# A change to a kernel

A Trainium2 kernel in Tile for eight cores. Each change is traced through the code before it is run; then its result is given, and at the end why.

## The inputs

From the reference program:

~~~python
kernel_name = 'mk_xattn_ffn_d1_seqx_r8_e41e6f'
~~~

The reference program's inputs, by name, type and shape, before any split over the cores:

~~~text
x: bfloat16 [32, 64, 256]
ctx_2048: bfloat16 [32, 64, 256]
L0_ffn_gate_kernel: bfloat16 [256, 8]
L0_ffn_w0_kernel: bfloat16 [8, 256, 512]
L0_ffn_w1_kernel: bfloat16 [8, 256, 512]
L0_ffn_wo_kernel: bfloat16 [8, 512, 256]
~~~

## The kernel

This version passes the check below.

~~~python
import numpy as np
from concourse import mybir, bass
ACT = mybir.ActivationFunctionType
ALU = mybir.AluOpType
AX = mybir.AxisListType
BF = mybir.dt.bfloat16
F32 = mybir.dt.float32
I32 = mybir.dt.int32
NE, D, M = 8, 256, 512
NT, NH, C = 2, 16, 64
NWARM = 6
SAFE = 60.0
def input_shard_spec():
    m = ("core_a", "core_b", "hbm")
    return {"x": (m, None, None), "ctx_2048": (m, None, None)}
def _consts():
    p = np.arange(128)
    ident = np.eye(128)
    tri = (p[:, None] < p[None, :]).astype(np.float32) - 256.0 * np.eye(128)
    hm = (p[:, None] // 8 == np.arange(NH)[None, :]).astype(np.float32)
    iota = np.broadcast_to(np.arange(C) - 256.0, (128, C))
    ones = np.full((128, 128), 1.0 / D)
    blk = (p[:, None] // 8 == p[None, :] // 8).astype(np.float32)
    low = np.broadcast_to(np.tril(np.ones((NE, NE)), -1).reshape(1, -1), (128, NE * NE))
    return hm, np.concatenate([ident, tri, iota, ones, blk, low], axis=1)
def kernel(tc, ins, outs):
    nc = tc.nc
    x, ctx = ins["x"], ins["ctx_2048"]
    gate, w0, w1, wo = (ins["L0_ffn_" + n + "_kernel"] for n in ("gate", "w0", "w1", "wo"))
    out = outs[0]
    import ml_dtypes
    hm_np, k_np = _consts()
    kd = nc.inline_tensor(k_np.astype(ml_dtypes.bfloat16), name="kconst")
    hd = nc.inline_tensor(hm_np.astype(np.float32), name="kheads")
    KW = k_np.shape[1]
    ENG = mybir.EngineType
    with tc.tile_pool(name="cst", bufs=1) as cst, tc.tile_pool(name="wts", bufs=1) as wts, \
            tc.tile_pool(name="act", bufs=1) as act, tc.tile_pool(name="pt", bufs=4) as ptp, \
            tc.tile_pool(name="ps", bufs=3, space=bass.MemoryType.PSUM) as ps, \
            tc.tile_pool(name="po", bufs=1, space=bass.MemoryType.PSUM) as po, \
            tc.tile_pool(name="pm", bufs=1, space=bass.MemoryType.PSUM) as pm:
        xs = act.tile([128, NT, 256], BF, name="xs")
        cs = act.tile([128, NT, 256], BF, name="cs")
        kc = cst.tile([128, KW], BF, name="kc")
        hm = cst.tile([128, NH], F32, name="hm")
        gb = wts.tile([128, 2, NE], BF, name="gb")
        xv = x[:, :, :].flatten_outer_dims().rearrange("(t p) d -> p t d", t=NT)
        cv = ctx[:, :, :].flatten_outer_dims().rearrange("(t p) d -> p t d", t=NT)
        nc.sync.dma_start(out=xs[:, 0], in_=xv[:, 0])
        nc.scalar.dma_start(out=cs[:], in_=cv)
        nc.sync.dma_start(out=hm[:], in_=hd[:, :])
        nc.sync.dma_start(out=xs[:, 1], in_=xv[:, 1])
        nc.sync.dma_start(out=kc[:], in_=kd[:, :])
        nc.sync.dma_start(out=gb[:], in_=gate[:, :].rearrange("(k p) e -> p k e", p=128))
        ident, tri = kc[:, 0:128], kc[:, 128:256]
        iota, ones, blk = kc[:, 256:256 + C], kc[:, 256 + C:384 + C], kc[:, 384 + C:512 + C]
        low = kc[:, 512 + C:512 + C + NE * NE].rearrange("p (a b) -> p a b", a=NE)
        w0s, w1s, wos = [], [], []
        wall = [wts.tile([128, NE * 1024], BF, name=f"wall{i}") for i in range(3)]
        for e in range(NE):
            a, b, c = (w[:, e * 1024:(e + 1) * 1024].rearrange("p (k m) -> p k m", k=k)
                       for w, k in zip(wall, (2, 2, 4)))
            nc.sync.dma_start(out=a, in_=w0[e].rearrange("(k p) m -> p k m", p=128))
            nc.sync.dma_start(out=b, in_=w1[e].rearrange("(k p) m -> p k m", p=128))
            nc.sync.dma_start(out=c, in_=wo[e].rearrange("(k p) d -> p k d", p=128))
            w0s.append(a), w1s.append(b), wos.append(c)
        warm = cst.tile([128, 512], BF, name="warm")
        e0 = cst.tile([128, 2], F32, name="e0")
        eps = cst.tile([128, 1], F32, name="eps")
        q = act.tile([128, NT, 256], BF, name="q")
        kma = [act.tile([128, NH * 256], BF, name=f"km{t}") for t in range(NT)]
        kms = [[kma[t][:, h * 256:(h + 1) * 256] for h in range(NH)] for t in range(NT)]
        vTa = act.tile([128, NT, 2, NH, 9], BF, name="vT")
        vT = [vTa[:, t] for t in range(NT)]
        xT = [act.tile([128, 2, 128], BF, name=f"xT{t}") for t in range(NT)]
        gh = wts.tile([128, 2, NE], BF, name="gh")
        gl = wts.tile([128, 2, NE], BF, name="gl")
        mv = [act.tile([128, 2], F32, name=f"mv{t}") for t in range(NT)]
        rs = [act.tile([128, 1], F32, name=f"rs{t}") for t in range(NT)]
        xg = [[act.tile([128, NE, C], BF, name=f"xg{t}{c}") for c in range(2)] for t in range(NT)]
        DT = [act.tile([128, 4, 128], BF, name=f"DT{t}") for t in range(NT)]
        mine = [act.tile([128, 256], BF, name=f"mine{t}") for t in range(3)]
        every = [act.tile([128, 8, 256], BF, name=f"every{t}") for t in range(3)]
        V, A, G, PE = nc.vector, nc.scalar, nc.gpsimd, nc.tensor
        def stats(src, dst, tag):
            st = act.tile([128, 6], F32, name="st" + tag)
            V.bn_stats(st[:], src)
            yield
            V.bn_aggr(dst, st[:])
        def rsqrt_steps(dst, var, tag):
            v = act.tile([128, 1], F32, name="v" + tag)
            y = act.tile([128, 1], F32, name="y" + tag)
            z = act.tile([128, 1], F32, name="z" + tag)
            a = act.tile([128, 1], F32, name="a" + tag)
            b = act.tile([128, 1], F32, name="b" + tag)
            V.tensor_scalar(v[:], var, 1e-5, 256.0, ALU.add, ALU.mult)
            yield
            V.tensor_scalar(y[:].bitcast(I32), v[:].bitcast(I32), -0.5, float(0x5F3759DF), ALU.mult, ALU.add)
            yield
            V.scalar_tensor_tensor(a[:], y[:], v[:], y[:], ALU.mult, ALU.mult)
            yield
            V.scalar_tensor_tensor(z[:], a[:], -3.0, y[:], ALU.add, ALU.mult)
            yield
            V.scalar_tensor_tensor(b[:], z[:], v[:], z[:], ALU.mult, ALU.mult)
            yield
            V.scalar_tensor_tensor(dst, b[:], -12.0, z[:], ALU.add, ALU.mult)
        def mkq(t):
            V.tensor_scalar(q[:, t], xs[:, t], mv[t][:, 0:1], rs[t][:], ALU.subtract, ALU.mult)
        def mkkm(t, h, eng=V):
            eng.tensor_scalar_mul(kms[t][h], cs[:, t, :], hm[:, h:h + 1])
        def mkT(src, tag):
            tp = (pm if tag == "m" else po).tile([128, NT, 2, 128], BF, name="tp", tag=tag)
            for t in range(NT):
                for c in range(2):
                    PE.transpose(tp[:, t, c, :], src[:, t, c * 128:(c + 1) * 128], ident)
            return tp
        def cpv(tp, t):
            V.tensor_copy(vT[t][:, :, :, 0:8], tp[:, t].rearrange("p c (h e) -> p c h e", e=8))
        def mkgate():
            gm = pm.tile([128, NE], F32, name="gm", tag="m")
            gf = wts.tile([128, 2, NE], F32, name="gf")
            for c in range(2):
                PE.matmul(gm[:], ones, gb[:, c, :], start=c == 0, stop=c == 1)
            V.tensor_tensor(gf[:], gb[:], gm[:].unsqueeze(1).broadcast_to([128, 2, NE]), ALU.subtract)
            V.tensor_copy(gh[:], gf[:])
            V.tensor_tensor(gl[:], gf[:], gh[:], ALU.subtract)
        class Chain:
            def __init__(self, t, ops):
                self.t, self.ops = t, ops
            def norm(self):
                t, ops = self.t, self.ops
                rc = act.tile([128, 2, NH], F32, name=f"rc{t}")
                on = act.tile([128, 2, NH, 8], BF, name=f"on{t}")
                V.reciprocal(rc[:], ops[:, :, :, 8])
                V.tensor_tensor(on[:], ops[:, :, :, 0:8],
                                rc[:].unsqueeze(3).broadcast_to([128, 2, NH, 8]), ALU.mult)
                self.onf = on[:].rearrange("p c h e -> p c (h e)")
            def resid(self):
                t = self.t
                tgt = pm.tile([128, 256], F32, name="xps", tag="m")
                for mc in range(2):
                    o = tgt[:, mc * 128:(mc + 1) * 128]
                    PE.matmul(o, xT[t][:, mc], ident, start=mc == 0, stop=False, skip_group_check=True)
                    PE.matmul(o, self.onf[:, mc], ident, start=False, stop=True, skip_group_check=True)
                self.x1 = tgt[:]
                if t == 0:
                    x1 = act.tile([128, 256], F32, name="x1")
                    V.tensor_copy(x1[:], tgt[:])
                    self.x1 = x1[:]
            def small(self, shape, dt, name):
                if self.t == 0:
                    return pm.tile(shape, dt, name=name, tag="m")
                return po.tile(shape, dt, name=name, tag="o")
            def logit(self):
                t = self.t
                self.lg = self.small([128, NE], F32, "lg")
                k = 0
                for src in (xT[t][:], self.onf):
                    for c in range(2):
                        for g in (gh, gl):
                            PE.matmul(self.lg[:], src[:, c, :], g[:, c, :], start=k == 0, stop=k == 7)
                            k += 1
            def top2(self):
                t = self.t
                self.L = act.tile([128, NE], F32, name=f"L{t}")
                self.mx = act.tile([128, 8], F32, name=f"mx{t}")
                self.mask = act.tile([128, NE], BF, name=f"mask{t}")
                self.mv2 = act.tile([128, 2], F32, name=f"mv2{t}")
                self.rs2 = act.tile([128, 1], F32, name=f"rs2{t}")
                sg = stats(self.x1, self.mv2[:], f"h{t}")
                next(sg)
                V.tensor_copy(self.L[:], self.lg[:])
                next(sg, None)
                V.max(self.mx[:], self.L[:])
                self.rq = rsqrt_steps(self.rs2[:], self.mv2[:, 1:2], f"h{t}")
                next(self.rq)
                V.tensor_scalar(self.mask[:], self.L[:], self.mx[:, 1:2], None, ALU.is_ge)
                next(self.rq)
            def rank(self):
                self.pp = self.small([128, NE], F32, "pp")
                PE.matmul(self.pp[:], tri, self.mask[:], start=True, stop=True)
            def onehot(self):
                t = self.t
                next(self.rq)
                self.Dm = act.tile([128, NE, C], BF, name=f"D{t}")
                V.scalar_tensor_tensor(self.Dm[:], iota.unsqueeze(1).broadcast_to([128, NE, C]), 0.0,
                                       self.pp[:].unsqueeze(2).broadcast_to([128, NE, C]),
                                       ALU.add, ALU.is_equal, accum_out=placed[:, t:t + 1])
                next(self.rq)
            def xhat(self):
                t = self.t
                next(self.rq)
                next(self.rq, None)
                self.xh = act.tile([128, 256], BF, name=f"xh{t}")
                V.tensor_scalar(self.xh[:], self.x1, self.mv2[:, 0:1], self.rs2[:], ALU.subtract, ALU.mult)
                self.dd = act.tile([128, 1], F32, name=f"dd{t}")
                V.scalar_tensor_tensor(self.dd[:], self.mx[:, 0:1], self.mx[:, 1:2], self.rs2[:],
                                       ALU.subtract, ALU.mult)
            def gather(self):
                t = self.t
                xps = []
                for c in range(2):
                    xp = ps.tile([128, NE, C], F32, name="xp", tag="s")
                    PE.matmul(xp[:].rearrange("p e s -> p (e s)"), self.xh[:, c * 128:(c + 1) * 128],
                              self.Dm[:].rearrange("p e s -> p (e s)"), start=True, stop=True)
                    if t == 0 or c == 1:
                        V.tensor_copy(xg[t][c][:], xp[:])
                    else:
                        A.copy(xg[t][c][:], xp[:])
            def weight(self):
                t = self.t
                th = act.tile([128, 1], F32, name=f"th{t}")
                A.activation(th[:], self.dd[:], ACT.Tanh, scale=0.5)
                self.th = th
            def weight2(self):
                t, th = self.t, self.th
                c2 = act.tile([128, 1], F32, name=f"c2{t}")
                cw = act.tile([128, NE], F32, name=f"cw{t}")
                G.tensor_scalar(c2[:], th[:], -0.5, 0.5, ALU.mult, ALU.add)
                G.tensor_scalar(cw[:], self.L[:], self.mx[:, 0:1], th[:], ALU.is_ge, ALU.mult)
                cwb = act.tile([128, NE], BF, name=f"cwb{t}")
                G.tensor_scalar(cwb[:], cw[:], c2[:], None, ALU.add)
                self.Dw = act.tile([128, NE, C], BF, name=f"Dw{t}")
                G.tensor_tensor(self.Dw[:], self.Dm[:], cwb[:].unsqueeze(2).broadcast_to([128, NE, C]), ALU.mult)
            def dtr(self):
                t = self.t
                pool, tag = (po, "o") if t == 0 else (pm, "m")
                dt_ = pool.tile([128, 4, 128], BF, name="dt_", tag=tag)
                for k in range(4):
                    PE.transpose(dt_[:, k], self.Dw[:, 2 * k:2 * k + 2, :].rearrange("p e s -> p (e s)"), ident)
                A.copy(DT[t][:], dt_[:])
        class Moe:
            def __init__(self, t):
                self.t = t
                self.hp, self.its = {}, {}
                self.ysb = [act.tile([128, 256], BF, name=f"ysb{t}{k}") for k in range(4)]
                self.acc = None
            def h(self, k, hs=(0, 1)):
                t = self.t
                hp = ps.tile([128, 2, 2, 2, 2, C], F32, name="hp", tag="s")
                for b in hs:
                    self.hp[k, b] = hp
                    for wi, ws in ((0, w0s), (1, w1s)):
                        for j in range(2):
                            e = 2 * k + j
                            for mm in range(2):
                                mc = 2 * b + mm
                                for c in range(2):
                                    PE.matmul(hp[:, wi, b, mm, j, :], ws[e][:, c, mc * 128:(mc + 1) * 128],
                                              xg[t][c][:, e, :], start=c == 0, stop=c == 1)
            def gs(self, k, hs=(0, 1)):
                si = ptp.tile([128, 2, 2, 2, C], BF, name="si")
                lo, hi = hs[0], hs[-1] + 1
                A.activation(si[:, lo:hi], self.hp[k, lo][:, 0, lo:hi], ACT.Silu)
                self.its[k, lo] = si
            def gm(self, k, hs=(0, 1)):
                lo, hi = hs[0], hs[-1] + 1
                it = ptp.tile([128, 2, 2, 2, C], BF, name="it")
                V.tensor_tensor(it[:, lo:hi], self.its[k, lo][:, lo:hi], self.hp[k, lo][:, 1, lo:hi], ALU.mult)
                for b in hs:
                    self.its[k, b] = it
            def g(self, k, hs=(0, 1)):
                self.gs(k, hs)
                self.gm(k, hs)
            def y(self, k, hs=(0, 1)):
                if hs[0] == 0:
                    self.yp = ps.tile([128, 256], F32, name="yp", tag="s")
                yp = self.yp[:]
                for b in hs:
                    for mm in range(2):
                        mc = 2 * b + mm
                        for j in range(2):
                            PE.matmul(yp[j * 64:(j + 1) * 64, :], self.its[k, b][:, b, mm, j, :],
                                      wos[2 * k + j][:, mc, :], start=mc == 0, stop=mc == 3)
                if hs[-1] == 1:
                    A.copy(self.ysb[k][:], yp)
            def parts(self):
                if self.t == 0:
                    return [(self.acc[0], slice(0, 128))]
                return [(self.acc[0], slice(0, 64)), (self.acc[1], slice(64, 128))]
            def base(self, onf):
                self.acc = [po.tile([128, 256], F32, name="acc", tag="o")]
                if self.t == 1:
                    self.acc.append(pm.tile([128, 256], F32, name="accb", tag="m"))
                for acc, p in self.parts():
                    PE.matmul(acc[p], ident[:, p], xs[:, self.t], start=True, stop=False, skip_group_check=True)
                for mc in range(2):
                    for acc, p in self.parts():
                        PE.matmul(acc[p, mc * 128:(mc + 1) * 128], onf[:, mc, p], ident,
                                  start=False, stop=False, skip_group_check=True)
            def s(self, k):
                for acc, p in self.parts():
                    PE.matmul(acc[p], DT[self.t][:, k, p], self.ysb[k][:], start=False, stop=k == 3,
                              skip_group_check=True)
            def fin(self):
                if self.t == 0:
                    A.copy(mine[0][:], self.acc[0][:])
                else:
                    A.copy(mine[2][64:128], self.acc[1][64:128])
                    V.tensor_copy(mine[1][0:64], self.acc[0][0:64])
        placed = act.tile([128, NT], F32, name="placed")
        ok = act.tile([128, 4], F32, name="ok")
        okp = act.tile([128, 1], BF, name="okp")
        peak = act.tile([128, 2, NT], F32, name="peak")
        bnd = act.tile([128, NT], F32, name="bnd")
        flag = act.tile([128, 1], I32, name="flag")
        def square(i, src):
            sq = act.tile([128, NT, 256], BF, name=f"sq{i}")
            V.tensor_tensor(sq[:], src[:], src[:], ALU.mult)
            return sq
        def bound(i, sq):
            nb = pm.tile([128, NT, 256], F32, name="nb", tag="m")
            PE.matmul(nb[:].rearrange("p t d -> p (t d)"), blk, sq[:].rearrange("p t d -> p (t d)"),
                      start=True, stop=True)
            V.tensor_reduce(peak[:, i], nb[:], AX.X, ALU.max)
        def verdict():
            G.tensor_tensor(bnd[:], peak[:, 0], peak[:, 1], ALU.mult)
            G.tensor_scalar(ok[:, 0:2], bnd[:], 8.0 * SAFE * SAFE, None, ALU.is_le)
            G.tensor_scalar(ok[:, 2:4], placed[:], 2.0, None, ALU.is_equal)
            G.tensor_tensor(ok[:, 0:2], ok[:, 0:2], ok[:, 2:4], ALU.mult)
            G.tensor_tensor(okp[:], ok[:, 0:1], ok[:, 1:2], ALU.mult)
        def raise_flag():
            fl = pm.tile([128, 1], F32, name="fl", tag="m")
            PE.matmul(fl[:], ones, okp[:], start=True, stop=True)
            V.tensor_scalar(flag[:], fl[:], 0.5, None, ALU.not_equal)
        def keepwarm(n):
            kw = ps.tile([128, 512], F32, name="kw", tag="s")
            for _ in range(n):
                PE.matmul(kw[:], warm[:, 0:128], warm[:], start=True, stop=True)
        def slow():
            with tc.tile_pool(name="sl", bufs=1) as sl:
                def T(shape, name, dt=F32):
                    return sl.tile(shape, dt, name="z" + name)
                sc = 8.0 ** -0.5
                o_all = T([128, NT, 2, NH * 9], "o")
                smx = T([128, 2 * NT], "mx")
                pr = T([128, 2 * NT, 2, 128], "pr", BF)
                pT = T([128, 2 * NT, 2, 128], "pT", BF)
                s_ps = ps.tile([128, 2 * NT, 256], F32, name="s_ps", tag="s")
                u_ps = ps.tile([128, 2, 512], F32, name="u_ps", tag="s")
                t_ps = u_ps[:, 0].bitcast(BF).rearrange("p (i c n) -> p i c n", i=2 * NT, c=2)
                a_ps = u_ps[:, 1, 0:18 * NT].rearrange("p (i f) -> p i f", f=9)
                with tc.For_i(0, NH, 1) as h:
                    for i in range(2 * NT):
                        t, mc = divmod(i, 2)
                        PE.matmul(s_ps[:, i], q[:, t, mc * 128:(mc + 1) * 128], kma[t][:, bass.ds(h * 256, 256)],
                                  start=True, stop=True)
                    V.tensor_reduce(smx[:], s_ps[:], AX.X, ALU.max)
                    V.tensor_scalar(smx[:], smx[:], -sc, None, ALU.mult)
                    for i in range(2 * NT):
                        A.activation(pr[:, i].rearrange("p c n -> p (c n)"), s_ps[:, i], ACT.Exp,
                                     bias=smx[:, i:i + 1], scale=sc)
                    for i in range(2 * NT):
                        for c in range(2):
                            PE.transpose(t_ps[:, i, c], pr[:, i, c], ident)
                    V.tensor_copy(pT[:], t_ps)
                    for i in range(2 * NT):
                        for c in range(2):
                            vv = vT[i // 2][:, c].rearrange("p h e -> p (h e)")
                            PE.matmul(a_ps[:, i], pT[:, i, c], vv[:, bass.ds(h * 9, 9)], start=c == 0, stop=c == 1)
                    V.tensor_copy(o_all[:].rearrange("p t m f -> p (t m) f")[:, :, bass.ds(h * 9, 9)], a_ps)
                rc = T([128, 2 * NT, NH], "rc")
                on = T([128, 2 * NT, NH, 8], "on", BF)
                ov_ = o_all[:].rearrange("p t m (h e) -> p (t m) h e", e=9)
                V.reciprocal(rc[:], ov_[:, :, :, 8])
                V.tensor_tensor(on[:], ov_[:, :, :, 0:8],
                                rc[:].unsqueeze(3).broadcast_to([128, 2 * NT, NH, 8]), ALU.mult)
                onf = on[:].rearrange("p (t c) h e -> p t c (h e)", c=2)
                x_ps = ps.tile([128, NT, 256], F32, name="x_ps", tag="s")
                l_ps = ps.tile([128, NT, NE], F32, name="l_ps", tag="s")
                for t in range(NT):
                    for mc in range(2):
                        o = x_ps[:, t, mc * 128:(mc + 1) * 128]
                        PE.matmul(o, xT[t][:, mc], ident, start=True, stop=False)
                        PE.matmul(o, onf[:, t, mc], ident, start=False, stop=True)
                    k = 0
                    for src in (xT[t][:], onf[:, t]):
                        for c in range(2):
                            for g in (gh, gl):
                                PE.matmul(l_ps[:, t], src[:, c, :], g[:, c, :], start=k == 0, stop=k == 7)
                                k += 1
                xx = T([128, NT, 256], "xx")
                L = T([128, NT, NE], "L")
                V.tensor_copy(xx[:], x_ps[:])
                V.tensor_copy(L[:], l_ps[:])
                smv, srs = T([128, NT, 2], "mv"), T([128, NT], "rs")
                xh = T([128, NT, 256], "xh", BF)
                for t in range(NT):
                    for _ in stats(xx[:, t], smv[:, t], f"z{t}"):
                        pass
                    for _ in rsqrt_steps(srs[:, t:t + 1], smv[:, t, 1:2], f"z{t}"):
                        pass
                    V.tensor_scalar(xh[:, t], xx[:, t], smv[:, t, 0:1], srs[:, t:t + 1], ALU.subtract, ALU.mult)
                gt, eq = T([128, NE, NE], "gt"), T([128, NE, NE], "eq")
                rank = T([128, NT, NE], "rk")
                for t in range(NT):
                    other = L[:, t].unsqueeze(1).broadcast_to([128, NE, NE])
                    this = L[:, t].unsqueeze(2).broadcast_to([128, NE, NE])
                    V.tensor_tensor(gt[:], other, this, ALU.is_gt)
                    V.tensor_tensor(eq[:], other, this, ALU.is_equal)
                    V.tensor_tensor(eq[:], eq[:], low, ALU.mult)
                    V.tensor_tensor(gt[:], gt[:], eq[:], ALU.add)
                    V.tensor_reduce(rank[:, t], gt[:], AX.X, ALU.add)
                sel = [T([128, NT, NE], f"sel{r}") for r in range(2)]
                val = [T([128, NT], f"val{r}") for r in range(2)]
                tmp = T([128, NT, NE], "tmp")
                for r in range(2):
                    V.tensor_scalar(sel[r][:], rank[:], float(r), None, ALU.is_equal)
                    V.tensor_tensor(tmp[:], sel[r][:], L[:], ALU.mult)
                    V.tensor_reduce(val[r][:], tmp[:], AX.X, ALU.add)
                dd, cw = T([128, NT], "dd"), T([128, NT, NE], "cw")
                V.tensor_tensor(dd[:], val[0][:], val[1][:], ALU.subtract)
                V.tensor_tensor(dd[:], dd[:], srs[:], ALU.mult)
                A.activation(dd[:], dd[:], ACT.Tanh, scale=0.5)
                V.tensor_scalar(val[0][:], dd[:], 0.5, 0.5, ALU.mult, ALU.add)
                V.tensor_scalar(val[1][:], dd[:], -0.5, 0.5, ALU.mult, ALU.add)
                for r in range(2):
                    V.tensor_tensor(sel[r][:], sel[r][:], val[r][:].unsqueeze(2).broadcast_to([128, NT, NE]), ALU.mult)
                V.tensor_tensor(cw[:], sel[0][:], sel[1][:], ALU.add)
                xh_ps = ps.tile([128, 2, NT, 128], BF, name="xh_ps", tag="s")
                for t in range(NT):
                    for c in range(2):
                        PE.transpose(xh_ps[:, c, t], xh[:, t, c * 128:(c + 1) * 128], ident)
                xhT = T([128, 2, 256], "xT", BF)
                V.tensor_copy(xhT[:], xh_ps[:].rearrange("p c t k -> p c (t k)"))
                hp = [ps.tile([128, 2, 2, 256], F32, name="shp", tag="s")] * 2
                y_ps = ps.tile([128, NT, 256], F32, name="y_ps", tag="s")
                si, it = T([128, 2, 256], "si", BF), T([128, 4, 256], "it", BF)
                with tc.For_i(0, NE, 1) as e:
                    for b in range(2):
                        for wi in range(2):
                            for mm in range(2):
                                for c in range(2):
                                    off = c * M + (2 * b + mm) * 128
                                    PE.matmul(hp[b][:, wi, mm], wall[wi][:, bass.ds(e * 1024 + off, 128)], xhT[:, c],
                                              start=c == 0, stop=c == 1)
                        A.activation(si[:], hp[b][:, 0], ACT.Silu)
                        V.tensor_tensor(it[:, 2 * b:2 * b + 2], si[:], hp[b][:, 1], ALU.mult)
                    for t in range(NT):
                        for mc in range(4):
                            PE.matmul(y_ps[:, t], it[:, mc, t * 128:(t + 1) * 128],
                                      wall[2][:, bass.ds(e * 1024 + mc * D, D)], start=mc == 0, stop=mc == 3)
                    for t in range(NT):
                        V.scalar_tensor_tensor(xx[:, t], y_ps[:, t], cw[:, t, bass.ds(e, 1)], xx[:, t],
                                               ALU.mult, ALU.add)
                A.activation(e0[:, 0:1], e0[:, 1:2], ACT.Silu)
                V.tensor_copy(mine[0][:], xx[:, 0])
                V.tensor_copy(xs[:, 1], xx[:, 1])
                for z in (ch1.onf, xg[1][0][:], xg[1][1][:], DT[1][:], m1.ysb[0][:], m1.its[1, 0][:]):
                    G.memset(z, 0.0)
                V.memset(m1.hp[2, 0][:], 0.0)
        ops_t, pts = {}, {}
        def S(i):
            t, g = divmod(i, 8)
            sp = ps.tile([128, 2, 2, 256], F32, name="sp", tag="s")
            for j in range(2):
                h = 2 * g + j
                for c in range(2):
                    PE.matmul(sp[:, j, c, :], kms[t][h][:, c * 128:(c + 1) * 128], q[:, t, :],
                              start=True, stop=True)
            pt = ptp.tile([128, 2, 2, 256], BF, name="pt")
            A.activation(pt[:], sp[:], ACT.Exp, scale=8.0 ** -0.5)
            pts[i] = pt
        def AV(i):
            t, g = divmod(i, 8)
            if g == 0:
                ops_t[t] = po.tile([128, 2, NH, 9], F32, name="ops", tag="o")
            for j in range(2):
                h = 2 * g + j
                for mc in range(2):
                    for c in range(2):
                        PE.matmul(ops_t[t][:, mc, h, :], pts[i][:, j, c, mc * 128:(mc + 1) * 128],
                                  vT[t][:, c, h, :], start=c == 0, stop=c == 1)
        with tc.collective(replica_groups=[list(range(8))], shared_outs=[e[:] for e in every], sems=3) as cc:
            with tc.manual_schedule(engines={ENG.PE, ENG.Activation, ENG.DVE}):
                V.memset(warm[:], 0.0)
                V.memset(e0[:], 1.0)
                V.memset(eps[:], 1e-5)
                G.memset(vTa[:], 1.0)
                A.activation(e0[:, 0:1], e0[:, 1:2], ACT.Sqrt)
                wp = pm.tile([128, 512], F32, name="wp", tag="m")
                for i in range(NWARM):
                    PE.matmul(wp[:], warm[:, 0:128], warm[:], start=True, stop=True)
                s0 = stats(xs[:, 0], mv[0][:], "q0")
                next(s0), next(s0, None)
                A.activation(rs[0][:], mv[0][:, 1:2], ACT.Sqrt, bias=eps[:])
                A.activation(e0[:, 0:1], e0[:, 1:2], ACT.Exp)
                tv = mkT(cs, "m")
                tx = mkT(xs, "o")
                mkkm(0, 0)
                V.reciprocal(rs[0][:], rs[0][:])
                mkkm(0, 1)
                mkq(0)
                s1 = stats(xs[:, 1], mv[1][:], "q1")
                mkkm(0, 2), mkkm(0, 3)
                cpv(tv, 0)
                for h in range(8, 16):
                    mkkm(1, h, G)
                S(0)
                S(1)
                V.tensor_copy(xT[0][:], tx[:, 0])
                V.tensor_copy(xT[1][:], tx[:, 1])
                next(s1)
                mkkm(0, 4)
                next(s1, None)
                mkkm(0, 5)
                cpv(tv, 1)
                r1 = rsqrt_steps(rs[1][:], mv[1][:, 1:2], "q1")
                for h in range(6, 16):
                    mkkm(0, h)
                    next(r1, None)
                mkq(1)
                sk = square(0, cs)
                sq = square(1, q)
                for i in range(2, 5):
                    S(i)
                    AV(i - 2)
                mkgate()
                for h in range(4):
                    mkkm(1, h)
                S(5)
                AV(3)
                bound(0, sk)
                for h in range(4, 8):
                    mkkm(1, h)
                S(6)
                AV(4)
                S(7)
                AV(5)
                bound(1, sq)
                for i in range(8, 10):
                    S(i)
                    AV(i - 2)
                ch0 = Chain(0, ops_t[0])
                m0, m1 = Moe(0), Moe(1)
                ch0.norm()
                S(10)
                AV(8)
                ch0.resid()
                S(11)
                AV(9)
                ch0.logit()
                ch0.top2()
                S(12)
                AV(10)
                ch0.rank()
                ch0.onehot()
                ch0.xhat()
                S(13)
                AV(11)
                S(14)
                AV(12)
                ch0.weight()
                ch0.weight2()
                S(15)
                AV(13)
                ch0.gather()
                AV(14)
                A.activation(e0[:, 0:1], e0[:, 1:2], ACT.Silu)
                keepwarm(3)
                AV(15)
                ch1 = Chain(1, ops_t[1])
                ch1.norm()
                m0.h(0)
                ch1.resid()
                ch1.logit()
                m0.gs(0)
                m0.h(1)
                ch1.top2()
                m0.gm(0)
                ch1.rank()
                m0.gs(1)
                m0.h(2)
                ch1.onehot()
                m0.gm(1)
                m0.y(0)
                m0.y(1)
                m0.gs(2)
                ch1.xhat()
                verdict()
                ch0.dtr()
                m0.h(3)
                m0.gm(2)
                ch1.gather()
                m0.gs(3)
                m0.base(ch0.onf)
                m0.s(0)
                m0.s(1)
                m0.y(2)
                m0.gm(3)
                ch1.weight()
                ch1.weight2()
                m1.h(0)
                m1.g(0)
                m1.h(1)
                raise_flag()
                m0.y(3)
                m1.y(0)
                m0.s(2)
                m0.s(3)
                m1.g(1)
                m0.fin()
                ch1.dtr()
                m1.h(2)
                bad = nc.values_load(flag[0:1, 0:1])
                with tc.If(bad != 0, preferred_fallthrough_block=False):
                    slow()
                m1.base(ch1.onf)
                m1.s(0)
                m1.g(2)
                m1.y(1)
                m1.h(3, [0])
                m1.g(3, [0])
                m1.h(3, [1])
                m1.g(3, [1])
                m1.s(1)
                m1.y(2)
                m1.y(3, [0])
                m1.y(3, [1])
                m1.s(2)
                m1.s(3)
                m1.fin()
            ov = out[:, :, :].flatten_outer_dims().rearrange("(r t p) d -> p t r d", t=NT, p=128)
            parts = ((0, slice(0, 128)), (1, slice(0, 64)), (1, slice(64, 128)))
            for i, (t, p) in enumerate(parts):
                cc.remote_dma_broadcast_einops(every[i][p], mine[i][p], remote_sem=cc.sems[i],
                                               repeat="R P F -> S P R F")
            for i, (t, p) in enumerate(parts):
                cc.wait_inc(cc.sems[i], 16, acquire=[every[i][p]])
                (nc.scalar if i == 2 else nc.sync).dma_start(out=ov[p, t], in_=every[i][p])
~~~

## The check

Each version is built for the chip and then run in the instruction-level simulator with its race detector on. The run must end, and the outputs must be finite and agree with the reference within bounds. A version can fail by a data race, a semaphore race, a deadlock, NaN or inf, wrong values, a read of memory that it has not written, or a refusal by the build. The simulator fills memory that was never written with NaN and refuses most reads of bytes that still belong to an earlier tile. Tile gives a tile its slot at its first write; tiles of one tag take their slots in the order in which the code first writes them, while other ready work may be reordered; a deadlock over slots is found when the kernel is built. The race detector takes semaphore waits and drains, with what follows from them, as order. Queue order serves between TensorE's matmuls and transposes, except in the row-tile case below; on another engine it does not order a compute instruction's write after an earlier compute instruction's read, whatever the distance. It also counts as data races, when nothing orders them, two engines on one PSUM bank and 32-partition quadrant, reads included; two matmuls from different row tiles of one tiling mode into one bank and quadrant; and two Pool instructions in which different Q7 cores both read or both write the same 16 partitions, the cores being counted from each operand's start partition. A wait on an engine's compute instruction covers its earlier compute instructions. Most reads of SBUF or PSUM bytes last written under another tensor's name are refused, padding included.

## Change 1, to the kernel above

~~~diff
--- before.py
+++ after.py
@@ -1,5 +1,6 @@
 import numpy as np
 from concourse import mybir, bass
+from concourse.libnrt import PhysicalAddress, get_dma_mask_from_physical, logical_to_physical_core_id
 ACT = mybir.ActivationFunctionType
 ALU = mybir.AluOpType
 AX = mybir.AxisListType
@@ -622,9 +623,22 @@
                 m1.fin()
             ov = out[:, :, :].flatten_outer_dims().rearrange("(r t p) d -> p t r d", t=NT, p=128)
             parts = ((0, slice(0, 128)), (1, slice(0, 64)), (1, slice(64, 128)))
+            inc = cc.remote_dma_broadcast_einops(every[0][:], mine[0][:], remote_sem=cc.sems[0],
+                                                 repeat="R P F -> S P R F")
+            cc.wait_inc(cc.sems[0], inc, acquire=[every[0][:]])
+            for arm in tc.SwitchCoreId([ENG.Pool]):
+                rank = arm.logical % 8
+                chip = [logical_to_physical_core_id(arm.logical - rank + r, arm.node_id_4, trn_type="TRN2")
+                        for r in range(8)]
+                masks = [get_dma_mask_from_physical(c, chip[0]) for c in chip]
+                root = PhysicalAddress.from_phys(chip[0])
+                for i in (1, 2):
+                    p = parts[i][1]
+                    cc.remote_dma(every[i][p, rank], mine[i][p], remote_sem=cc.sems[i], pid=root.pnc,
+                                  routing_id=root.rid, dma_engine_mask=masks[rank])
+                if rank == 0:
+                    for i in (1, 2):
+                        cc.wait_inc(cc.sems[i], sum(bin(m).count("1") for m in masks),
+                                    acquire=[every[i][parts[i][1]]])
             for i, (t, p) in enumerate(parts):
-                cc.remote_dma_broadcast_einops(every[i][p], mine[i][p], remote_sem=cc.sems[i],
-                                               repeat="R P F -> S P R F")
-            for i, (t, p) in enumerate(parts):
-                cc.wait_inc(cc.sems[i], 16, acquire=[every[i][p]])
                 (nc.scalar if i == 2 else nc.sync).dma_start(out=ov[p, t], in_=every[i][p])
~~~

### Trace

1. The diff, hunk by hunk.
 - Import hunk: adds `PhysicalAddress`, `get_dma_mask_from_physical`, `logical_to_physical_core_id`. No buffer is touched.
 - Exchange 0: the broadcast of `mine[0]` into `every[0]` on `cc.sems[0]` is written out of the loop, with `inc` as the wait count and `acquire=[every[0][:]]`.
 - New `tc.SwitchCoreId([ENG.Pool])` arms: each core sends `mine[1][0:64]` and `mine[2][64:128]` by `cc.remote_dma` into `every[i][p, rank]` at one destination, on `cc.sems[1]` and `cc.sems[2]`.
 - New waits on `cc.sems[1]` and `cc.sems[2]`, under `if rank == 0`.
 - Removed: the broadcast loop and the loop of `cc.wait_inc(cc.sems[i], 16, ...)` over i = 0, 1, 2. The three output DMAs stay, on every core.

2. Exchange 0. The old slice for i = 0 was `slice(0, 128)`, which is all of `every[0]`, shape [128, 8, 256], and of `mine[0]`, shape [128, 256]. The new `[:]` names the same bytes. `mine[0]` is written whole, by `A.copy(mine[0][:], self.acc[0][:])` in `m0.fin()`, and again by `slow()` if that branch is taken. Does a wait for `inc` differ from the former 16? The count is what the issuing call returned. The old constant for the same call was 16, so a returned 16 gives the same wait; the library body is left out. Each core broadcasts to all, so on each core the eight rank columns of `every[0]` are filled before the wait passes, and `acquire` names them.

3. Shapes and sources of the new sends. For i = 1, `p` is 0:64: source `mine[1][0:64]` is [64, 256] bf16, destination `every[1][0:64, rank]` is [64, 256]. `m1.fin()` writes `mine[1][0:64]` with `V.tensor_copy`. For i = 2, `p` is 64:128: source `mine[2][64:128]` is written by `A.copy`, destination `every[2][64:128, rank]` is [64, 256]. SBUF to SBUF, equal dtypes, 512 contiguous bytes per partition. Sources are fully written before reading, and Tile orders a Pool-issued read after the tracked writes.

4. The destination, by hand. `chip` is a list of eight physical cores for logical `arm.logical - rank + r`. `root` is `PhysicalAddress.from_phys(chip[0])`, and both `pid=root.pnc` and `routing_id=root.rid` come from it.
 - Core 0, rank 0: writes column 0 of `every[1]` and `every[2]` on core 0.
 - Core 3, rank 3: writes column 3 on core 0.
 - Core 7, rank 7: writes column 7 on core 0.
 The columns are disjoint, so the eight senders do not overlap on core 0. No line sends anything from `mine[1]` or `mine[2]` to cores 1 to 7.

5. Could a remote write reach core 0 before its buffer is ready? Each sender has first passed the wait on `cc.sems[0]`, which needs core 0's own contribution as well, so core 0 has reached its exchange. `every[1]` and `every[2]` have no earlier local writer or reader in the printed code. Nothing on core 0 races with the arriving columns.

6. Core 0's wait count. Each sender uses `masks[rank]`, and the root waits for the sum of the set bits of all eight masks on each of `sems[1]` and `sems[2]`. If each selected engine posts one increment, every sender's bits are counted once and the wait passes only after all eight have landed. The Trainium skill says of DMA completion that the semaphore counts the engines that took part and only the full count means all data landed; for HWDGE the sequencer adds the remainder to 16. Whether `remote_dma` with a mask adds the popcount or 16 is decided in a library body not printed, and no verdict is placed on it.

7. Different increments on one semaphore. `sems[1]` receives only i = 1 sends and `sems[2]` only i = 2 sends, eight senders each, awaited in one final sum. No intermediate value is used, so an early finisher cannot release the root on a partial sum, given the count in step 6.

8. The removed waits. On each core the old code had three: `sems[0]`, `sems[1]`, `sems[2]`, each with its own acquire. Now core 0 has three and cores 1 to 7 have only the one on `sems[0]`. What reads the bytes that those waits covered? The closing loop:
 `(nc.scalar if i == 2 else nc.sync).dma_start(out=ov[p, t], in_=every[i][p])`
 It stands outside the `SwitchCoreId` loop and under no rank test.

9. That loop on core 0. i = 0 reads `every[0]`, filled by the broadcast. i = 1 reads `every[1][0:64]`, all eight columns filled by step 4. i = 2 reads `every[2][64:128]`, likewise. The output there is complete: 128 rows for t = 0, 64 and 64 for t = 1, times eight ranks.

10. The same loop on core 3. i = 0 is good. i = 1 reads `every[1][0:64]`, [64, 8, 256]. Who wrote those bytes on core 3? Candidates: its own send goes to core 0, even its own column; the other seven sends go to core 0; no memset names `every`; `slow()` clears other tiles only, namely `ch1.onf`, `xg`, `DT[1]`, `ysb`, `its` and `hp`. So no column of `every[1]` on core 3 has a writer. i = 2 meets the same in `every[2][64:128]`, issued from the scalar queue. Core 7 behaves identically.

11. Can a rank test excuse this? `if rank == 0` guards only the waits. Tile traces the root's arm as acquiring `every[1]` and `every[2]`, so the build may see a writer before the read, but on cores 1 to 7 that arm does not run. At run time the read finds memory that was filled with NaN and never written. Were it allowed through, the t = 1 rows of `out` on seven cores would be NaN. If only core 0's output were compared, the values would be right, yet the DMA on the others still reads unwritten bytes.

12. Remaining places. The two queues used for output are unchanged and are not transposes. SBUF use does not grow: no new tile. Computation before the exchange is untouched.

13. Weighing. The certain fault is on cores 1 to 7: the output DMAs of `every[1]` and `every[2]` read bytes that nothing wrote there, on every schedule. NaN in the output is its consequence and comes after it. A hang from the wait count on core 0 is only possible and rests on unseen code. A refusal by the build has no line behind it. The forecast is a failure by a read of never-written memory, with a remaining chance of passing if only the root's result is examined.

Verdict before the run: it reads memory that it has not written, or goes out of bounds (chance of passing: 17 in 100).

### Result

The version read memory that it had not written, or went out of bounds.

~~~text
concourse.bass_interp.WorkerFailure: Worker process crashed during simulation: 2 (exit code 1), 4 (exit code 1), 5 (exit code 1), 6 (exit code 1)
Worker 2 raised RuntimeError: Attempt to read data for sbuf tensor every2_179 (id: 40) accessed memory that's uninitialized
(The other workers' errors are in this exception's `raised`, and on stderr.)
~~~

## Why change 1 failed

Another version passed the same check. Against the failing version:

~~~diff
--- before.py
+++ after.py
@@ -626,7 +626,8 @@
             inc = cc.remote_dma_broadcast_einops(every[0][:], mine[0][:], remote_sem=cc.sems[0],
                                                  repeat="R P F -> S P R F")
             cc.wait_inc(cc.sems[0], inc, acquire=[every[0][:]])
-            for arm in tc.SwitchCoreId([ENG.Pool]):
+            nc.sync.dma_start(out=ov[:, 0], in_=every[0][:])
+            for arm in tc.SwitchCoreId([ENG.Pool, ENG.SP]):
                 rank = arm.logical % 8
                 chip = [logical_to_physical_core_id(arm.logical - rank + r, arm.node_id_4, trn_type="TRN2")
                         for r in range(8)]
@@ -640,5 +641,4 @@
                     for i in (1, 2):
                         cc.wait_inc(cc.sems[i], sum(bin(m).count("1") for m in masks),
                                     acquire=[every[i][parts[i][1]]])
-            for i, (t, p) in enumerate(parts):
-                (nc.scalar if i == 2 else nc.sync).dma_start(out=ov[p, t], in_=every[i][p])
+                        nc.sync.dma_start(out=ov[parts[i][1], 1], in_=every[i][parts[i][1]])
~~~

Each core's `cc.remote_dma` targets `pid=root.pnc`, `routing_id=root.rid`, and `root` comes from `chip[0]`. Column `rank` of `every[1]` and `every[2]` is thus filled on core 0 alone; a core of another rank receives nothing in either. The closing loop `(nc.scalar if i == 2 else nc.sync).dma_start(out=ov[p, t], in_=every[i][p])` has no rank test, so core 1 (worker 2 in the message) reads `every[2][64:128]`, which nothing wrote: the tensor the message names.

The wait does not stop it. A read after the join waits for the largest announced total over the arms, and the join pads the other arms up to it; that count certifies no data there. The message reports the unwritten read for worker 2; the errors of 4, 5 and 6 are not printed, likely the same.

The second hunk removes the loop and puts the `every[1]` and `every[2]` reads inside `if rank == 0`; the first writes `ov[:, 0]` on all cores and adds `ENG.SP` to the switch. The bad read is gone. Cores other than the root now leave the `ov[..., 1]` rows unwritten, and the check passed.

On a chip (not run), the loop would store leftover SBUF bytes in those rows while core 0's would be right. Whether that harms depends on whether the other cores' rows are used, which the code does not settle.

The trace in hindsight. Step 10 decided it: "no column of `every[1]` on core 3 has a writer", and the same for `every[2]`; the message names `every2` on worker 2.

Step 5 is false: "Each sender has first passed the wait on `cc.sems[0]`". `cc.wait_inc` by default holds no engine; this core's later accesses to `every[0]` wait, but the sends of `mine[1]` and `mine[2]` do not.

Step 8 is false: "cores 1 to 7 have only the one on `sems[0]`". The reads after the join wait there too, for the padded total.

Step 6 left the popcount open; the passing run waits for the same sum, ends, and draws no race report, so in the simulator the sends post that sum: a smaller total would hang, and an increment beyond the sum would be unordered against the wait. Step 11's remark on what the build sees was a guess.

To carry over. When a broadcast is replaced by sends to one root, check that every later read of the receive buffer is confined to the root's arm; a padded count after the join lets the other cores read bytes no one sent.
